# A change to a kernel

A Trainium2 kernel in raw Bass. Each change is traced through the code before it is run; then its result is given, and at the end why.

## The inputs

From the reference program:

~~~python
kernel_name = 'mk_decoder_preln_d4_seqx_r8_2d96be'
~~~

The reference program's inputs, by name, type and shape:

~~~text
x: float32 [4, 256, 256]
ctx_1024: float32 [4, 256, 128]
L0_attn_Wq: float32 [256, 256]
L0_attn_bq: float32 [256]
L0_attn_Wk: float32 [64, 256]
L0_attn_bk: float32 [64]
L0_attn_Wv: float32 [64, 256]
L0_attn_bv: float32 [64]
L0_attn_Wo: float32 [256, 256]
L0_attn_bo: float32 [256]
L0_xattn_in_proj_w: float32 [256, 128]
L0_xattn_conv_w: float32 [256, 1, 4]
L0_xattn_conv_b: float32 [256]
L0_xattn_x_proj_w: float32 [40, 256]
L0_xattn_dt_proj_w: float32 [256, 8]
L0_xattn_dt_proj_b: float32 [256]
L0_xattn_A_log: float32 [256, 16]
L0_xattn_D: float32 [256]
L0_ffn_ln1_w: float32 [256]
L0_ffn_wq: float32 [256, 2048]
L0_ffn_wk: float32 [256, 512]
L0_ffn_wv: float32 [256, 512]
L0_ffn_wo: float32 [2048, 256]
L0_ffn_ln2_w: float32 [256]
L0_ffn_gate_w: float32 [256, 8]
L0_ffn_w1: float32 [8, 256, 1024]
L0_ffn_w2: float32 [8, 1024, 256]
L0_ffn_w3: float32 [8, 256, 1024]
L1_attn_Wq: float32 [256, 256]
L1_attn_bq: float32 [256]
L1_attn_Wk: float32 [256, 256]
L1_attn_bk: float32 [256]
L1_attn_Wv: float32 [256, 256]
L1_attn_bv: float32 [256]
L1_attn_convq_w: float32 [256, 1, 3]
L1_attn_convq_b: float32 [256]
L1_attn_convk_w: float32 [256, 1, 3]
L1_attn_convk_b: float32 [256]
L1_attn_ssm_kernel: float32 [256, 256]
L1_attn_D_skip: float32 [256]
L1_attn_Wo: float32 [256, 256]
L1_attn_bo: float32 [256]
L1_xattn_in_proj_w: float32 [256, 128]
L1_xattn_conv_w: float32 [256, 4]
L1_xattn_conv_b: float32 [256]
L1_xattn_x_proj_w: float32 [40, 256]
L1_xattn_dt_proj_w: float32 [256, 8]
L1_xattn_dt_proj_b: float32 [256]
L1_xattn_A_log: float32 [256, 16]
L1_xattn_D: float32 [256]
L1_ffn_w_gating: float32 [2, 256, 1024]
L1_ffn_w_linear: float32 [1024, 256]
L2_attn_wq: float32 [512, 256]
L2_attn_wk: float32 [128, 256]
L2_attn_wv: float32 [64, 256]
L2_attn_wo: float32 [256, 256]
L2_attn_lambda_q1: float32 [8]
L2_attn_lambda_k1: float32 [8]
L2_attn_lambda_q2: float32 [8]
L2_attn_lambda_k2: float32 [8]
L2_xattn_Wq: float32 [256, 2048]
L2_xattn_Wk: float32 [128, 2048]
L2_xattn_Wv: float32 [128, 2048]
L2_xattn_Wo: float32 [2048, 256]
L2_xattn_gq: float32 [128]
L2_xattn_gk: float32 [128]
L2_ffn_ln1_w: float32 [256]
L2_ffn_ln2_w: float32 [256]
L2_ffn_kv_d_w: float32 [256, 64]
L2_ffn_q_d_w: float32 [256, 64]
L2_ffn_k_u_w: float32 [64, 128]
L2_ffn_v_u_w: float32 [64, 256]
L2_ffn_q_u_w: float32 [64, 128]
L2_ffn_rope_k_w: float32 [256, 128]
L2_ffn_rope_q_w: float32 [64, 128]
L2_ffn_o_w: float32 [256, 256]
L2_ffn_sh_gate: float32 [256, 128]
L2_ffn_sh_up: float32 [256, 128]
L2_ffn_sh_down: float32 [128, 256]
L2_ffn_r_gate: float32 [7, 256, 128]
L2_ffn_r_up: float32 [7, 256, 128]
L2_ffn_r_down: float32 [7, 128, 256]
L2_ffn_router_w: float32 [256, 7]
L2_ffn_router_b: float32 [7]
L3_attn_q_w: float32 [256, 256]
L3_attn_k_w: float32 [16, 256]
L3_attn_v_w: float32 [16, 256]
L3_attn_o_w: float32 [256, 256]
L3_xattn_Wq: float32 [128, 128]
L3_xattn_bq: float32 [128]
L3_xattn_Wk: float32 [128, 128]
L3_xattn_bk: float32 [128]
L3_ffn_gate_w: float32 [256, 768]
L3_ffn_up_w: float32 [256, 768]
L3_ffn_down_w: float32 [768, 256]
L3_ffn_gate_scale: float32 [768]
L3_ffn_up_scale: float32 [768]
L3_ffn_down_scale: float32 [256]
~~~

## The kernel

This version passes the check below. Parts that the changes do not touch are left out, as marked.

~~~python
import math
from contextlib import ExitStack
import numpy as np
import concourse.bass as bass
from concourse import mybir
F32 = mybir.dt.float32
F32R = mybir.dt.float32r
BF16 = mybir.dt.bfloat16
U32 = mybir.dt.uint32
U16 = mybir.dt.uint16
I32 = mybir.dt.int32
ALU = mybir.AluOpType
ACT = mybir.ActivationFunctionType
AX = mybir.AxisListType
P = 128
NB = 4
S = 256
D = 256
DC = 128
NT = NB * S // P
TOK = NB * S
# ... lines 22 to 25 left out
def nc_constants():
# ... lines 27 to 35 left out
    cos = np.concatenate([np.cos(ang), np.cos(ang)], 1).reshape(2, P, 8).transpose(1, 0, 2)
    sin = np.concatenate([-np.sin(ang), np.sin(ang)], 1).reshape(2, P, 8).transpose(1, 0, 2)
# ... lines 38 to 65 left out
def pack_inputs(inp):
# ... lines 67 to 88 left out
    out = {
# ... lines 90 to 106 left out
        "w_l2f": pk("l2f", dict(ln1=col(g[m + "ln1_w"]), ln2=col(g[m + "ln2_w"]), kvd=kt(g[m + "kv_d_w"]), qd=kt(g[m + "q_d_w"]),
                                kvu=np.concatenate([g[m + "k_u_w"], g[m + "v_u_w"]], 1), rk=kt(g[m + "rope_k_w"]),
                                qru=np.concatenate([g[m + "q_u_w"], g[m + "rope_q_w"]], 1), ow=kt(g[m + "o_w"]), rw=kt(g[m + "router_w"]), rb=g[m + "router_b"])),
# ... lines 110 to 137 left out
    def tick(self):
        self.sent += self.step
        return self.h, self.step
# ... lines 141 to 149 left out
        self.ps = ctx.enter_context(nc.psum_tensor("ps", [P, 8, 512], F32))
# ... lines 151 to 156 left out
        self.cos = self.kf[:, 128:144].rearrange("p (q d) -> p q d", q=2)
        self.sin = self.kf[:, 144:160].rearrange("p (q d) -> p q d", q=2)
# ... lines 159 to 169 left out
    def sig(self, name, step=1):
        if name not in self.sigs:
            self.sigs[name] = Sig(self.nc, self.ctx, name, step)
        return self.sigs[name]
# ... lines 174 to 223 left out
class Norm:
# ... lines 225 to 228 left out
    def dve(self, rms, nth=1, half=False):
        k, dve, v = self.k, self.k.dve, self.k.sig("v")
        st, mv, r, dst, src = self.st, self.mv, self.r, self.dst, self.src
        ms, sq, xn = k.sig("mean_square"), k.sig("root"), k.sig("normed")
# ... lines 233 to 252 left out
        for i in range(NT):
            if rms:
                dve.tensor_scalar(dst[:, i, :], src[:, i, :], r[:, i:i + 1], None, ALU.mult).then_inc(*xn.tick())
            else:
                dve.tensor_scalar(dst[:, i, :], src[:, i, :], mv[:, i, 0:1], r[:, i:i + 1],
                                  ALU.subtract, ALU.mult).then_inc(*xn.tick())
# ... lines 259 to 262 left out
class Turned:
# ... lines 264 to 272 left out
    def act(self):
        k, tp, xa = self.k, self.k.sig("turned"), self.k.sig("turned_act")
        for g in (0, 3):
# ... lines 276 to 278 left out
            if self.scale is None:
                k.act.copy(out, k.ps[:, g, :]).then_inc(*xa.tick())
# ... lines 281 to 295 left out
def rope_dve(k, s, o, heads, half, off=0):
    dve, v = k.dve, k.sig("v")
    def tab(t, lo, n):
        return t[:, half, lo:lo + n].unsqueeze(1).to_broadcast([P, heads, n])
    dve.wait_ge(*v.now())
    dve.tensor_tensor(o[:, :, 0:4], s[:, :, off + 4:off + 8], tab(k.sin, 0, 4), ALU.mult).then_inc(*v.tick())
    dve.tensor_tensor(o[:, :, 4:8], s[:, :, off:off + 4], tab(k.sin, 4, 4), ALU.mult).then_inc(*v.tick())
    dve.wait_ge(*v.now())
    dve.tensor_tensor(s[:, :, off:off + 8], s[:, :, off:off + 8], tab(k.cos, 0, 8), ALU.mult).then_inc(*v.tick())
    dve.wait_ge(*v.now())
    dve.tensor_tensor(s[:, :, off:off + 8], s[:, :, off:off + 8], o, ALU.add).then_inc(*v.tick())
def project_pe(k, t, out, xT, w, bias=None):
    n = w.shape[1]
    for c in range(n):
        last = k.pe.matmul(out, xT[:, c, t * P:(t + 1) * P], w[:, c, :], start=c == 0, stop=bias is None and c == n - 1)
    if bias is not None:
        last = k.pe.matmul(out, k.ones[0:1, :], bias, start=False, stop=True)
    last.then_inc(*k.sig("projected").tick())
def out_projection(k, tag, o, wo, acc, bias=None):
    with ExitStack() as cx:
        oT = k.buffers(cx, tag)("oT", [P, 2, TOK])
        turn = Turned(k, oT, o)
        pj, v = k.sig("projected"), k.sig("v")
# ... lines 319 to 326 left out
        def dve():
            for t in range(NT):
                k.dve.wait_ge(*pj(t + 1))
# ... lines 330 to 333 left out
class Scan:
# ... lines 335 to 347 left out
        self.low_ps, self.low_sb, self.bc_ps, self.bc_sb = k.sig("low_ps"), k.sig("low_sb"), k.sig("bc_ps"), k.sig("bc_out")
# ... lines 349 to 361 left out
    def pe_step(self, n, bank, free):
# ... lines 363 to 382 left out
        else:
            d, hf = divmod(n - self.DT[0], 2)
            pe.wait_ge(*self.low_sb(hf + 1))
# ... lines 386 to 389 left out
    def act_step(self, n, bank):
        act, ac = self.k.act, self.chain
        if n in self.INNER:
            d, hf = divmod(n - self.INNER[0], 2)
            act.wait_ge(*self.in_ps(n - self.INNER[0] + 1))
            act.copy(self.xp[:, d, 2 * hf:2 * hf + 2, 3:3 + S], bank.rearrange("p (b s) -> p b s", s=S)).then_inc(*self.in_sb.tick())
# ... lines 396 to 399 left out
        if n in self.LOW:
            hf = n - self.LOW[0]
            act.wait_ge(*self.low_ps(hf + 1))
            act.copy(self.low[:, hf * HALF:(hf + 1) * HALF], bank[0:8, :]).then_inc(*self.low_sb.tick())
# ... lines 404 to 545 left out
    pe, act, dve, ps = k.pe, k.act, k.dve, k.ps
# ... lines 547 to 580 left out
class Ssm:
# ... lines 582 to 589 left out
        self.low_ps, self.low_sb, self.bc_out = k.sig("low_ps"), k.sig("low_sb"), k.sig("blk0", 16)
# ... lines 591 to 606 left out
    def act_inner(self, banks):
        k = self.k
        for d in range(2):
            for hf in range(2):
                k.act.wait_ge(*self.in_ps(2 * d + hf + 1))
                k.act.copy(self.xp[:, d, 2 * hf:2 * hf + 2, 3:3 + S], banks[2 * d + hf].rearrange("p (b s) -> p b s", s=S)).then_inc(*self.in_sb.tick())
# ... lines 613 to 643 left out
    def act_low(self, banks):
        for hf in range(2):
            self.k.act.wait_ge(*self.low_ps(hf + 1))
            self.k.act.copy(self.low[:, hf * HALF:(hf + 1) * HALF], banks[hf][0:40, :]).then_inc(*self.low_sb.tick())
    def sp_rows(self):
        self.k.sp.wait_ge(*self.low_sb(2))
        self.k.sp.dma_start(self.k.bc_rows, self.low[8:40, :]).then_inc(*self.bc_out.tick())
    def pe_dt(self, banks):
        for d in range(2):
            for hf in range(2):
                self.k.pe.wait_ge(*self.low_sb(hf + 1))
# ... lines 655 to 657 left out
    def dve_dt(self, banks):
        for d in range(2):
            t = self.th[:, d].rearrange("p (h b) s -> p h (b s)", h=2)
            self.k.dve.wait_ge(*self.dt_ps(d + 1))
            self.k.dve.tensor_scalar(t, banks[d], self.w["dtb"][:, d:d + 1], None, ALU.add).then_inc(*self.dt_in.tick())
# ... lines 663 to 712 left out
    def sp(self, g):
        k, (i, r) = self.k, (g // 3 + 2, g % 3)
        for i in ([0, 1] if g == 0 else [i] if r == 2 and i < self.STEPS else []):
# ... lines 716 to 723 left out
            k.sp.dma_start(self.bc[:, i % self.RING, :, :], src.to_broadcast([P, 2, HALF])).then_inc(*self.fetched[i % self.RING].tick())
# ... lines 725 to 776 left out
class Heads:
    def __init__(self, H, KV, hd, causal, batches, values):
        self.H, self.KV, self.hd, self.causal, self.NB2, self.values = H, KV, hd, causal, batches, values
        self.R = 32 if 3 * hd + 2 <= 32 else 64
        self.PAR = P // self.R
        self.NJ = H // self.PAR
        self.KS = max(KV, self.PAR)
        self.KJ = self.KS // self.PAR
        self.shared = self.KJ < self.NJ
        self.octets = [(m, half) for m in range(self.NJ // 4) for half in range(self.PAR // 2)]
        self.parts = [(0, 0), (0, 1), (1, None)] if causal else [(0, 0), (0, 1), (1, 0), (1, 1)]
        self.units = [(j, half) for j in range(self.NJ) for half in range(self.PAR // 2)]
    def rows(self, par, n):
        return slice(self.R * par, self.R * par + n)
    def kj(self, j):
        return j * self.KJ // self.NJ
    def value(self, j, par):
        return self.kj(j) * self.PAR + par if self.KV >= self.PAR else 0
def small_attention(k, tag, hs, q, kk, vv, o, scan=None):
    pe, act, dve, pool, sp, ps = k.pe, k.act, k.dve, k.pool, k.sp, k.ps
# ... lines 797 to 822 left out
    uses, place = {"units": [], "others": []}, {}
# ... lines 824 to 841 left out
    def pair(*u):
        banks = ring(*u)
# ... lines 844 to 856 left out
    with ExitStack() as cx:
        sb = k.buffers(cx, tag)
        sq, sk = sb("sq", [P, 2, H, R], F32R), sb("sk", [P, 2, KS, R], F32R)
        QT = [sb(f"QT{i}", [P, NJ, S], F32R) for i in range(3)]
        KT = [sb(f"KT{i}", [P, KJ, S], F32R) for i in range(3)]
# ... lines 862 to 868 left out
        def at_pe():
            def turn(b, i):
                kind, x, m = turns[i]
                st = (sk if kind == "k" else sq)[:, :, :, :].bitcast(F32).rearrange("p t h r -> p t (h r)")
                banks = ring("turn", b, i)
# ... lines 874 to 881 left out
            def unit(b, u):
                z, (j, half) = b % 3, hs.units[u]
                banks = ring("unit", b, u)
# ... lines 885 to 899 left out
            def turn_rows(b):
                banks = ring("rows", b, 0)
# ... lines 902 to 929 left out
            def weigh(O):
                b, (m, half) = O // NO, hs.octets[O % NO]
                banks = pair("weigh", O, 0)
# ... lines 933 to 942 left out
            def back(O):
                banks = pair("back", O, 0)
# ... lines 945 to 973 left out
        def at_act():
            def high(b, is_q):
# ... lines 976 to 979 left out
                act.copy(st[:, :, :, 0:hd], heads_of(src, b, n)).then_inc(*hi_ok.tick())
            def take_turned(b, i):
                kind, x, m = turns[i]
                dst, banks = (KT if kind == "k" else QT)[b % 3], ring("turn", b, i)
# ... lines 984 to 986 left out
                if m == 4:
                    act.copy(dst[:, x:x + 4, :].rearrange("p (a j) s -> p a (j s)", a=2), banks).then_inc(*t_sb.tick())
                else:
                    act.copy(dst[:, x:x + m, :].rearrange("p j s -> p (j s)"), banks[:, 0, 0:m * S]).then_inc(*t_sb.tick())
            def exponent(n):
# ... lines 992 to 995 left out
                banks = ps[:, 4 + 2 * (n % 2):6 + 2 * (n % 2), :]
                if p is None:
                    act.activation(PT[:, O % 2, :, 1, :, P:S], banks.rearrange("p a (j s) -> p a j s", s=P), ACT.Exp, scale=scale).then_inc(*weighed.tick())
                else:
                    act.activation(PT[:, O % 2, :, kt, 2 * p:2 * p + 2, :].rearrange("p a j s -> p a (j s)"), banks, ACT.Exp, scale=scale).then_inc(*weighed.tick())
            def copy_out(O):
# ... lines 1002 to 1004 left out
                act.copy(oT4[:, O % 2, :, :], pair("weigh", O, 0)).then_inc(*copied.tick())
# ... lines 1006 to 1113 left out
def l0_attention(k, scan):
    w, v = k.w["l0a"], k.sig("v")
    pe, act, dve, pool, ps = k.pe, k.act, k.dve, k.pool, k.ps
    pj, cleared, turned_qk, roped = k.sig("projected"), k.sig("cleared"), k.sig("q_taken"), k.sig("v_ready")
    taken = k.sig("kv_taken")
    with ExitStack() as cx:
        sb = k.buffers(cx, "l0a_")
        qk, vv, o = sb("qk", [P, NT, 320]), sb("v", [P, NT, 8, 32]), sb("o", [P, NT, D])
        with ExitStack() as c2:
            s2 = k.buffers(c2, "l0a_")
            xn, xT, rot = s2("xn", [P, NT, D]), s2("xT", [P, 2, TOK]), s2("rot", [P, 4, 40, 8])
# ... lines 1125 to 1148 left out
            def rope(t):
# ... lines 1150 to 1154 left out
                dve.wait_ge(*pj(t + 1))
                if t >= 4:
                    dve.wait_ge(*roped(t - 3))
                dve.tensor_tensor(out, s, table(k.cos, 0, 8), ALU.mult).then_inc(*turned_qk.tick())
                dve.tensor_tensor(r[:, :, 0:4], s[:, :, 4:8], table(k.sin, 0, 4), ALU.mult).then_inc(*turned_qk.tick())
                dve.tensor_tensor(r[:, :, 4:8], s[:, :, 0:4], table(k.sin, 4, 4), ALU.mult).then_inc(*turned_qk.tick())
                dve.tensor_copy(vv[:, t, :, 0:8], src[:, 320:384].rearrange("p (h d) -> p h d", d=8)).then_inc(*taken.tick())
# ... lines 1162 to 1175 left out
            def at_pool():
                scan.pool_pads()
                pool.memset(vv[:, :, :, :], 1.0).then_inc(*cleared.tick())
                for t in range(NT):
                    pool.wait_ge(*turned_qk(3 * t + 3))
                    pool.tensor_tensor(qk[:, t, :], qk[:, t, :], rot[:, t % 4].rearrange("p h d -> p (h d)"), ALU.add).then_inc(*roped.tick())
# ... lines 1182 to 1225 left out
def l0_ffn(k, scan):
    w = k.w["l0f"]
    with ExitStack() as cx:
        sb = k.buffers(cx, "l0f_")
        h, xT = sb("h", [P, NT, D]), sb("xT", [P, 2, TOK])
        with ExitStack() as c2:
            xn = k.buffers(c2, "l0f_")("xn", [P, NT, D])
# ... lines 1233 to 1248 left out
        with ExitStack() as c2:
            xn, slots = k.buffers(c2, "l0f_")("xn2", [P, NT, D]), Slots(k, c2)
            l0f_router(k, h, xT, xn, slots)
            l0f_experts(k, scan, h, xn, slots)
def l0f_attention(k, h, xT, scan):
    pe, act, dve, pool, sp, ps = k.pe, k.act, k.dve, k.pool, k.sp, k.ps
# ... lines 1255 to 1258 left out
    proj, q_sb, k_sb, v_sb = k.sig("projected"), k.sig("q_taken"), k.sig("k_taken"), k.sig("v_ready")
# ... lines 1260 to 1271 left out
    uses, place = [], {}
# ... lines 1273 to 1275 left out
        place[u] = i
# ... lines 1277 to 1291 left out
    with ExitStack() as cx:
# ... lines 1293 to 1300 left out
        def at_pe():
# ... lines 1302 to 1323 left out
            def score(u):
                g, b, p = split(u)
                z, t0 = g % 2, b * S
                if u % 8 == 0:
                    pe.wait_ge(*q_sb(4 * g + 4))
                    pe.wait_ge(*k_sb(2 * g + 2))
# ... lines 1330 to 1350 left out
            def weigh(u):
# ... lines 1352 to 1355 left out
                pe.wait_ge(*v_sb(g + 1))
# ... lines 1357 to 1386 left out
        def at_act():
# ... lines 1388 to 1397 left out
            def take(g, i):
                act.wait_ge(*proj(7 * g + i + 1))
                bank = ring("A", g, i)
                if i < 6:
                    if i == 0 and g >= 2:
                        act.wait_ge(*scored(8 * (g - 1)))
                    act.copy(qT[:, g % 2, i % 3, i // 3 * HALF:(i // 3 + 1) * HALF], bank).then_inc(*q_sb.tick())
                else:
                    if g >= 2:
                        act.wait_ge(*product(8 * (g - 1)))
                    act.copy(vt[:, g % 2].rearrange("p t d -> p (t d)"), bank).then_inc(*v_sb.tick())
            def take_turned(u):
# ... lines 1410 to 1412 left out
                act.copy(pT[:, u % 2, 0, :], ps[:, 4, 0:384]).then_inc(*t_act.tick())
            def take_out(u):
# ... lines 1415 to 1418 left out
                act.copy(oT[:, g % 2, p, b * S:(b + 1) * S], ring("V", u, 0)[:, 0:S]).then_inc(*taken.tick())
            def high(g):
# ... lines 1421 to 1423 left out
                act.copy(wh[:, g % 2, :], slab[:, g % 2, 0:768]).then_inc(*w_hi.tick())
            for hf in range(2):
                act.copy(xh[:, :, hf * HALF:(hf + 1) * HALF], xT[:, :, hf * HALF:(hf + 1) * HALF]).then_inc(*x_hi.tick())
# ... lines 1427 to 1444 left out
        def at_dve():
            def largest(u):
# ... lines 1447 to 1449 left out
                banks, m = ps[:, 2 * (u % 2):2 * (u % 2) + 2, :], neg[:, u % 3, :, :]
                dve.tensor_reduce(m[:, 0, :], banks[:, :, 0:P], AX.X, ALU.max).then_inc(*vc.tick())
                dve.tensor_reduce(m[:, 1, :], banks[:, :, P:P + S], AX.X, ALU.max).then_inc(*vc.tick())
                dve.wait_ge(*vc.now())
                dve.tensor_scalar(m, m, -scale, None, ALU.mult).then_inc(*peaked.tick())
            def take_k(g, i):
# ... lines 1456 to 1458 left out
                dve.tensor_copy(kT[:, g % 2, i // 3 * HALF:(i // 3 + 1) * HALF], ring("A", g, i)).then_inc(*k_sb.tick())
# ... lines 1460 to 1529 left out
class Slots:
# ... lines 1531 to 1535 left out
        self.before, self.again, self.limit, self.block = sb("before", [P, P]), sb("again", [P, 8, NT]), sb("limit", [P, 4]), sb("block", [P, NBLK])
# ... lines 1537 to 1557 left out
    def dve(self, pr):
# ... lines 1559 to 1599 left out
        step(dve.tensor_tensor(s["past"][:, :, :], s["end"][:, :].unsqueeze(1).to_broadcast([P, NBLK, 8]),
                               self.block[:, :].unsqueeze(2).to_broadcast([P, NBLK, 8]), ALU.is_le))
# ... lines 1602 to 1604 left out
def l0f_router(k, h, xT, xn, slots):
    w, v = k.w["l0f"], k.sig("v")
    pe, act, dve = k.pe, k.act, k.dve
    pj, taken, ex = k.sig("projected"), k.sig("q_taken"), k.sig("router_exp")
    with ExitStack() as cx:
        sb = k.buffers(cx, "l0f_")
        pr, mx, sm = sb("pr", [P, NT, 8]), sb("mx", [P, NT]), sb("sm", [P, NT])
        norm, turn = Norm(k, cx, "l0f_rn2", xn, h), Turned(k, xT, xn, w["ln2"])
        def bc(t):
            return t[:, :].unsqueeze(2).to_broadcast([P, NT, 8])
        def at_pe():
            turn.pe(k.sig("normed"))
            turn.wait_tile(pe, 7)
            for t in range(NT):
                project_pe(k, t, k.ps[:, 4, t * 8:(t + 1) * 8], xT, w["gw"])
# ... lines 1620 to 1625 left out
        def at_dve():
            norm.dve(True)
            turn.dve()
            dve.wait_ge(*pj(NT))
# ... lines 1630 to 1645 left out
def l0f_experts(k, scan, h, xn, slots):
    w = k.w["l0f"]
    pe, act, dve, pool, sp, ps = k.pe, k.act, k.dve, k.pool, k.sp, k.ps
# ... lines 1649 to 1661 left out
    with ExitStack() as cx:
# ... lines 1663 to 1671 left out
        def at_pe():
# ... lines 1673 to 1680 left out
            def up(n):
# ... lines 1682 to 1685 left out
                for i, (at, ready, free) in enumerate(((0, up1, relu), (512, up3, gated))):
# ... lines 1687 to 1689 left out
                    for f in range(2):
                        out, fs = bank[:, f * BLOCK:(f + 1) * BLOCK], slice(f * P, (f + 1) * P)
                        for c in range(2):
                            hi, lo = part(wh, n, at, c)[:, fs], part(wl, n, at, c)[:, fs]
                            pe.matmul(out, hi, xh[:, j % 2, c, :], start=c == 0, stop=False)
                            pe.matmul(out, hi, xl[:, j % 2, c, :], start=False, stop=False)
                            last = pe.matmul(out, lo, xh[:, j % 2, c, :], start=False, stop=c == 1)
# ... lines 1697 to 1725 left out
        def at_act():
            def cut(n):
# ... lines 1728 to 1730 left out
                act.copy(wh[:, n % 2, :], raw[:, n % 4, :]).then_inc(*w_hi.tick())
# ... lines 1732 to 1737 left out
            def take_out(j):
# ... lines 1739 to 1741 left out
                act.copy(yb[:, j % 2, :, :].rearrange("p q d -> p (q d)"), ps[:, 4 + j % 2, :]).then_inc(*taken.tick())
# ... lines 1743 to 1789 left out
        def at_pool():
            pool.wait_ge(*k.loaded("clear"))
            for r in range(2):
                for t in range(NT):
                    pool.indirect_dma_start(xs, bass.IndirectOffsetOnAxis(slots.slot[:, r, t:t + 1], 0), xn[:, t, :], None).then_inc(*spread.tick())
# ... lines 1795 to 1853 left out
def l1_attention(k):
    w, v = k.w["l1a"], k.sig("v")
    pe, act, dve, pool, ps = k.pe, k.act, k.dve, k.pool, k.ps
    pj, taken, padded, conv = k.sig("projected"), k.sig("q_taken"), k.sig("cleared"), k.sig("conv")
    turned, kv_sb, f_ps, f_sb, kern_ps, kern_sb = k.sig("turned"), k.sig("kv_taken"), k.sig("freq_ps"), k.sig("freq_sb"), k.sig("kern_ps"), k.sig("kern_sb")
    pre, prod_d, prod_p, y_ps, y_ok = k.sig("pool_chain"), k.sig("prod_dve"), k.sig("prod_pool"), k.sig("y_ps"), k.sig("y_ready")
    with ExitStack() as cx:
        sb = k.buffers(cx, "l1a_")
        dft, q, kv = sb("dft", [P, 4, 2, 256]), sb("q", [P, 2, NB, S]), sb("kv", [P, 2, NB, S])
# ... lines 1863 to 1865 left out
        with ExitStack() as c2:
            s2 = k.buffers(c2, "l1a_")
            xn, xT = s2("xn", [P, NT, D]), s2("xT", [P, 2, TOK])
            qp, kp, vv = s2("qp", [P, 2, NB, 2 + S]), s2("kp", [P, 2, NB, 2 + S]), s2("v", [P, 2, NB, S])
            norm, turn = Norm(k, c2, "l1a_", xn, k.x), Turned(k, xT, xn)
            JOBS = [(n, dst, off, d, hf) for n, dst, off in (("q", qp, 2), ("k", kp, 2), ("v", vv, 0)) for d in range(2) for hf in range(2)]
            def at_pe():
                turn.pe(k.sig("normed"))
                turn.wait_tile(pe, 7)
                for i, (n, dst, off, d, hf) in enumerate(JOBS):
# ... lines 1876 to 1879 left out
                    last.then_inc(*pj.tick())
            def at_act():
                norm.act()
                turn.act()
                for i, (n, dst, off, d, hf) in enumerate(JOBS):
                    act.wait_ge(*pj(i + 1))
                    act.activation(dst[:, d, 2 * hf:2 * hf + 2, off:off + S], ps[:, (4 + i) % 8, :].rearrange("p (b s) -> p b s", s=S),
                                   ACT.Identity, bias=w["b" + n][:, d:d + 1]).then_inc(*taken.tick())
            def at_dve():
# ... lines 1889 to 1891 left out
                for d in range(2):
# ... lines 1893 to 1902 left out
                    dve.tensor_tensor(kv[:, d], kv[:, d], vv[:, d], ALU.mult).then_inc(*v.tick())
# ... lines 1904 to 1909 left out
        with ExitStack() as c2:
            s2 = k.buffers(c2, "l1a_")
            kvT, K = s2("kvT", [P, 2, NB, D]), s2("K", [P, 2, 2, D])
            Xf, Y, tm = s2("Xf", [P, 2, 2, NB, D]), s2("Y", [P, 2, 2, NB, D]), s2("tm", [P, 2, NB, D])
# ... lines 1914 to 1918 left out
            def at_pe():
# ... lines 1920 to 1930 left out
                pe.wait_ge(*kv_sb(4))
# ... lines 1932 to 1945 left out
                for t in range(NT):
                    pe.wait_ge(*y_ok(2 if t < 4 else 4))
                    project_pe(k, t, ps[:, (2 + t) % 8, 0:D], kv[:, :, :, :].rearrange("p d b s -> p d (b s)"), w["wo"], w["bo"])
            def at_act():
                for i, (lt, b0) in enumerate(TURNS):
                    act.wait_ge(*turned(i + 1))
                    act.copy(flat(kvT[:, lt, b0:b0 + 2, :]), ps[:, i, :]).then_inc(*kv_sb.tick())
                for i, (cs, f, hf) in enumerate(FREQ):
                    act.wait_ge(*f_ps(i + 1))
                    act.copy(flat(Xf[:, cs, f, 2 * hf:2 * hf + 2, :]), ps[:, (6 + i) % 8, :]).then_inc(*f_sb.tick())
            def bk(cs, f):
                return K[:, cs, f, :].unsqueeze(1).to_broadcast([P, NB, D])
            def at_dve():
# ... lines 1959 to 1975 left out
                for t in range(NT):
                    dve.wait_ge(*pj(t + 1))
# ... lines 1978 to 1994 left out
        self.k, self.M, self.I, self.limit = k, sb("M", [P, 3, HALF]), sb("I", [P, 3, HALF]), sb("limit", [P, 1])
# ... lines 1996 to 2000 left out
        act, I = self.k.act, self.I[:, slot, :]
# ... lines 2002 to 2005 left out
        act.activation(I, src, ACT.Square, scale=2.0 ** 50).then_inc(*self.sq.tick())
        act.wait_ge(*self.sq(2 * n + 1))
        act.activation(I, I, ACT.Relu, bias=self.limit[:, 0:1]).then_inc(*self.sq.tick())
# ... lines 2009 to 2021 left out
        dve, M, I, v = self.k.dve, self.M[:, slot, :], self.I[:, slot, :], self.k.sig("v")
# ... lines 2023 to 2061 left out
def l1_ffn(k):
    pe, act, dve, pool, ps = k.pe, k.act, k.dve, k.pool, k.ps
# ... lines 2064 to 2067 left out
    with ExitStack() as cx:
# ... lines 2069 to 2071 left out
        w8, x8 = sb("w8", [P, 6144], BF16), sb("x8", [P, 2, TOK], F8)
        act8, ex = sb("act8", [P, 2, 8, HALF], BF16), sb("ex", [P, 2, HALF], BF16)
        quant = Quantise(k, sb)
        with ExitStack() as c2:
            s2 = k.buffers(c2, "l1f_")
            xn, xT = s2("xn", [P, NT, D]), s2("xT", [P, 2, TOK])
            norm, turn = Norm(k, c2, "l1f_", xn, k.x), Turned(k, xT, xn)
# ... lines 2079 to 2122 left out
        def at_act():
            def take(n):
# ... lines 2125 to 2128 left out
                act.copy(gb[:, j, :], ps[:, (2 * n) % 6, :]).then_inc(*g_sb.tick())
# ... lines 2130 to 2134 left out
            def take_out(t):
# ... lines 2136 to 2138 left out
                act.copy(ob[:, t % 2, :], ps[:, 6 + t % 2, 0:D]).then_inc(*o_sb.tick())
# ... lines 2140 to 2188 left out
def l2_attention(k):
    w, v = k.w["l2a"], k.sig("v")
    LI = 0.8 - 0.6 * math.exp(-0.3 * 12)
    pe, act, dve, pool, ps = k.pe, k.act, k.dve, k.pool, k.ps
    pj, q_sb, kv_sb, ones_ok, v_ok = k.sig("projected"), k.sig("q_taken"), k.sig("kv_taken"), k.sig("cleared"), k.sig("v_ready")
    lam_in, lam_ex, lam_sub, lam_ps = k.sig("lam_in"), k.sig("lam_exp"), k.sig("lam_sub"), k.sig("lam_ps")
    with ExitStack() as cx:
        sb = k.buffers(cx, "l2a_")
        qq, kk, vv, oo = sb("q", [P, 2 * NT, D]), sb("k", [P, 2 * NT, 64]), sb("v", [P, NT, 8, 32]), sb("o", [P, 2 * NT, D])
        lam, l1, l2 = sb("lam", [P, 1]), sb("lt", [1, 2, 8]), sb("ls", [1, 2])
        with ExitStack() as c2:
            s2 = k.buffers(c2, "l2a_")
            xn, xT, rot = s2("xn", [P, NT, D]), s2("xT", [P, 2, TOK]), s2("rot", [P, 40, 8])
            norm, turn = Norm(k, c2, "l2a_", xn, k.x), Turned(k, xT, xn)
            q4, k4 = (t[:, :, :].rearrange("p t (h d) -> p t h d", d=8) for t in (qq, kk))
            def at_pe():
                turn.pe(k.sig("normed"))
                pe.wait_ge(*k.loaded("l2a"))
                for t in range(NT):
                    turn.wait_tile(pe, t)
                    project_pe(k, t, ps[:, (4 + t) % 8, :], xT, w["wq"])
                for t in range(NT):
                    pe.wait_ge(*q_sb(2 * t + 2))
                    project_pe(k, t, ps[:, (4 + t) % 8, 0:192], xT, w["wkv"])
                pe.wait_ge(*kv_sb(2))
# ... lines 2214 to 2216 left out
            def at_act():
                norm.act()
                turn.act()
                for t in range(NT):
                    act.wait_ge(*pj(t + 1))
                    act.copy(qq[:, t, :], ps[:, (4 + t) % 8, 0:256]).then_inc(*q_sb.tick())
                    act.copy(qq[:, NT + t, :], ps[:, (4 + t) % 8, 256:512]).then_inc(*q_sb.tick())
                for t in range(NT):
                    act.wait_ge(*pj(NT + t + 1))
                    act.copy(kk[:, t, :], ps[:, (4 + t) % 8, 0:64]).then_inc(*kv_sb.tick())
                    act.copy(kk[:, NT + t, :], ps[:, (4 + t) % 8, 64:128]).then_inc(*kv_sb.tick())
                act.wait_ge(*lam_in(1))
                act.activation(l2[:, :], l2[:, :], ACT.Exp).then_inc(*lam_ex.tick())
            def at_dve():
# ... lines 2231 to 2236 left out
                for t in range(NT):
                    for s in range(2):
                        dve.wait_ge(*q_sb(2 * t + s + 1))
                        rope_dve(k, q4[:, s * NT + t], rot[:, 0:32], 32, t % 2)
                dve.wait_ge(*ones_ok(1))
                for t in range(NT):
                    dve.wait_ge(*kv_sb(2 * t + 2))
                    dve.tensor_copy(vv[:, t, :, 0:8], ps[:, (4 + t) % 8, 128:192].rearrange("p (h d) -> p h d", d=8)).then_inc(*v_ok.tick())
                    for s in range(2):
                        rope_dve(k, k4[:, s * NT + t], rot[:, 32:40], 8, t % 2)
# ... lines 2247 to 2250 left out
            def at_pool():
                pool.memset(vv[:, :, :, :], 1.0).then_inc(*ones_ok.tick())
# ... lines 2253 to 2257 left out
        small_attention(k, "l2a_a_", Heads(32, 8, 8, True, 2 * NB, lambda b, kt: 2 * (b % NB) + kt), qq, kk, vv, oo)
# ... lines 2259 to 2264 left out
def l2_cross(k):
    w, vc = k.w["l2x"], k.sig("v")
    pe, act, dve, pool, sp, ps = k.pe, k.act, k.dve, k.pool, k.sp, k.ps
    hd, H, N = 128, 16, NB * 16
    scale = 1.0 / math.sqrt(hd)
    k_in, q_in, vo_in, c_in = k.sig("slab0", 16), k.sig("slab1", 16), k.sig("out0", 16), k.sig("out1", 16)
    k_ps, k_sb, q_ps, q_sb, q_sq = k.sig("projected"), k.sig("k_taken"), k.sig("q_ps"), k.sig("q_taken"), k.sig("q_squared")
# ... lines 2272 to 2281 left out
    STEPS = [(b, s) for b in range(NB + 1) for s in range(H)]
    uses = [u for b, s in STEPS if b < NB for u in pieces(b, s)]
    place = {u: i for i, u in enumerate(uses)}
    def bank(*u):
        return ps[:, 6 + place[u] % 2, :]
    def bank_free(*u):
        if place[u] < 2:
            return vc(0)
        kind, b, i = uses[place[u] - 2]
        if kind == "keys":
            return k_sb(8 * b + i + 1)
# ... lines 2293 to 2297 left out
    with ExitStack() as cx:
        sb = k.buffers(cx, "l2x_")
        xT, wk, wq, wvo = sb("xT", [P, 2, TOK]), sb("wk", [P, 2048]), sb("wq", [P, 2, 2048]), sb("wvo", [P, H, D])
# ... lines 2301 to 2304 left out
        with ExitStack() as c2:
            xn = k.buffers(c2, "l2x_")("xn", [P, NT, D])
            norm, turn = Norm(k, c2, "l2x_", xn, k.x), Turned(k, xT, xn)
# ... lines 2308 to 2314 left out
        QT, KT = [sb(f"qT{i}", [P, H, S]) for i in range(2)], [sb(f"kT{i}", [P, H, S]) for i in range(2)]
# ... lines 2316 to 2319 left out
        def at_pe():
# ... lines 2321 to 2394 left out
            for it, s in STEPS + [(NB + 1, s) for s in range(4)]:
# ... lines 2396 to 2404 left out
                if it < NB:
                    for u in pieces(it, s):
                        piece(*u)
        def at_act():
# ... lines 2409 to 2416 left out
            def copy_out(n):
# ... lines 2418 to 2420 left out
                act.copy(oT[:, n % 2, :], ps[:, 4, n % 2 * S:(n % 2 + 1) * S]).then_inc(*o_sb.tick())
            def take_queries(b, i):
# ... lines 2423 to 2427 left out
                act.copy(QT[b % 2][:, 2 * i:2 * i + 2, :].rearrange("p h s -> p (h s)"), bank("queries", b, i)).then_inc(*q_sb.tick())
                act.wait_ge(*k_sum(2 * b + i // 4 + 1))
                act.activation(sq[:, 2 * i:2 * i + 2, :].rearrange("p h s -> p (h s)"), bank("queries", b, i), ACT.Square).then_inc(*q_sq.tick())
            def take_out_weights(i):
                act.wait_ge(*vo_ps(i + 1))
                act.copy(wvo[:, 2 * i:2 * i + 2, :].rearrange("p h n -> p (h n)"), bank("outw", 0, i)).then_inc(*vo_sb.tick())
# ... lines 2434 to 2437 left out
            for it, s in STEPS + [(NB + 1, s) for s in range(4)]:
# ... lines 2439 to 2443 left out
                if it < NB:
# ... lines 2445 to 2451 left out
        def at_dve():
# ... lines 2453 to 2470 left out
            def take_keys(b, i):
# ... lines 2472 to 2474 left out
                dve.tensor_copy(Kb[:, i // 4, i % 4 * 4:i % 4 * 4 + 4, :].rearrange("p h d -> p (h d)"), bank("keys", b, i)).then_inc(*k_sb.tick())
# ... lines 2476 to 2478 left out
            def means(b):
                rq, rk = (rs[:, b % 2, y, :, :].rearrange("p t h -> p (t h)") for y in (1, 0))
                dve.wait_ge(*k_sum(2 * b + 2))
                dve.tensor_scalar(rk, rk, 1.0 / hd, EPS, ALU.mult, ALU.add).then_inc(*vc.tick())
# ... lines 2483 to 2491 left out
            def rescale(b, c):
                part = Kb[:, :, 4 * c:4 * c + 4, :]
                dve.tensor_tensor(part, part, rs[:, b % 2, 0, :, 4 * c:4 * c + 4].unsqueeze(3).to_broadcast([P, 2, 4, hd]), ALU.mult).then_inc(*scaled.tick())
# ... lines 2495 to 2504 left out
            for it, s in STEPS + [(NB + 1, s) for s in range(4)]:
# ... lines 2506 to 2508 left out
                if it < NB and s == 12:
# ... lines 2510 to 2515 left out
                if it < NB:
                    todo = pieces(it, s)
                    for kind, b, i in todo:
                        if kind == "keys":
                            take_keys(b, i)
                    if s in (3, 6):
                        key_sums(it, s // 3 - 1)
                    for kind, b, i in todo:
                        if kind == "sums":
                            means(b)
                        elif kind == "turn":
                            take_turned(b, i)
                    if s in (12, 13, 14):
                        rescale(it, s - 11)
                if m >= 4 and (m - 4) % H == H - 1:
                    add((m - 4) // H)
        def at_pool():
            def square(b, i):
                part = Kb[:, i // 2, i % 2 * 8:i % 2 * 8 + 8, :].rearrange("p h d -> p (h d)")
                pool.wait_ge(*k_sb(8 * b + 2 * i + 2))
                if b and i == 0:
                    pool.wait_ge(*sums(b))
                pool.tensor_tensor(sq[:, 4 * i:4 * i + 4, :].rearrange("p h s -> p (h s)"), part, part, ALU.mult).then_inc(*squared.tick())
            def normalise(n):
                pool.wait_ge(*inverse(n + 1))
                pool.tensor_tensor(pr[:, n % 3, :, :], pr[:, n % 3, :, :], rc[:, n % 3, :].unsqueeze(2).to_broadcast([P, 2, S]), ALU.mult).then_inc(*normed.tick())
            for it, s in STEPS:
                m = H * (it - 1) + s
                if m >= 0:
                    normalise(m)
                if it < NB and 1 <= s < 5:
                    square(it, s - 1)
        def at_sp():
            sp.dma_start(wv, k.dram["g_l2x"][:, 6144:8192].rearrange("p (h c) -> p h c", h=H)).then_inc(*vo_in.tick())
            sp.dma_start(wo[:, :, :], k.dram["g_l2x"][:, 8192:12288]).then_inc(*vo_in.tick())
            for s in (k_in, q_in, c_in):
                sp.wait_ge(*s.now())
            sp.wait_ge(*vo_in.now())
        at_pe()
        at_act()
        at_dve()
        at_pool()
        at_sp()
        k.barrier()
def l2_ffn(k):
    w = k.w["l2f"]
# ... lines 2562 to 2581 stand in the diff
                    for z, name in enumerate(("kvd", "qd")):
                        for hf in range(2):
# ... lines 2584 to 2599 stand in the diff
                    turn.act()
                    for i in range(4):
# ... lines 2602 to 2639 stand in the diff
        l2f_experts(k, h, xT, cw)
def l2f_router(k, h, xT, pr, cw):
    w, v = k.w["l2f"], k.sig("v")
    pe, act, dve, ps = k.pe, k.act, k.dve, k.ps
    pj, ex = k.sig("projected"), k.sig("router_exp")
    with ExitStack() as cx:
        xn = k.buffers(cx, "l2f_")("xn2", [P, NT, D])
        norm, turn = Norm(k, cx, "l2f_rn2", xn, h), Turned(k, xT, xn, w["ln2"])
        p7 = pr[:, :, 0:7]
        def at_pe():
            turn.pe(k.sig("normed"))
            turn.wait_tile(pe, 7)
            for t in range(NT):
                project_pe(k, t, ps[:, 4, t * 8:t * 8 + 7], xT, w["rw"], w["rb"])
        def at_act():
            norm.act()
            turn.act()
            act.wait_ge(*pj(NT))
            act.activation(p7, ps[:, 4, 0:64].rearrange("p (t e) -> p t e", e=8)[:, :, 0:7], ACT.Exp, scale=-1.0).then_inc(*ex.tick())
        def at_dve():
            norm.dve(True)
            turn.dve()
            dve.memset(cw[:, :, :], 0.0625).then_inc(*v.tick())
            dve.wait_ge(*ex(1))
            dve.tensor_scalar(p7, p7, 1.0, None, ALU.add).then_inc(*v.tick())
            dve.wait_ge(*v.now())
            dve.reciprocal(p7, p7).then_inc(*v.tick())
            top2_weights(k, "l2f_t2", pr, 7, cx)
            dve.wait_ge(*v.now())
            dve.tensor_scalar(cw[:, :, 1:8], p7, 0.0625, None, ALU.mult)
        at_pe()
        at_act()
        at_dve()
        k.barrier()
def l2f_experts(k, h, xT, cw):
    pe, act, dve, pool, sp, ps, v = k.pe, k.act, k.dve, k.pool, k.sp, k.ps, k.sig("v")
    NE = 8
    ew_in = [k.sig("slab0", 16), k.sig("slab1", 16)]
    up1, up3, ex, gated, hidden, down, added = k.sig("up1"), k.sig("up3"), k.sig("relu"), k.sig("gated"), k.sig("g_hi"), k.sig("down"), k.sig("added")
    with ExitStack() as cx:
        sb = k.buffers(cx, "l2f_")
        ew, hT, sg = sb("ew", [P, 2, 768]), sb("hT", [P, 2, TOK]), sb("sg", [P, 2, HALF])
# ... lines 2682 to 2750 left out
def l3_attention(k):
    w, v = k.w["l3a"], k.sig("v")
    pe, act, dve, pool, ps = k.pe, k.act, k.dve, k.pool, k.ps
    pj, q_sb, ones_ok = k.sig("projected"), k.sig("q_taken"), k.sig("cleared")
    with ExitStack() as cx:
        sb = k.buffers(cx, "l3a_")
        q, kk, vv, o = sb("q", [P, NT, D]), sb("k", [P, NT, 16]), sb("v", [P, NT, 1, 32]), sb("o", [P, NT, D])
        with ExitStack() as c2:
            s2 = k.buffers(c2, "l3a_")
            xn, xT = s2("xn", [P, NT, D]), s2("xT", [P, 2, TOK])
            norm, turn = Norm(k, c2, "l3a_", xn, k.x), Turned(k, xT, xn)
            def at_pe():
                turn.pe(k.sig("normed"))
                pe.wait_ge(*k.loaded("l3a"))
                for t in range(NT):
                    turn.wait_tile(pe, t)
                    project_pe(k, t, ps[:, (4 + t) % 8, 0:288], xT, w["wqkv"])
            def at_act():
                norm.act()
                turn.act()
                for t in range(NT):
                    act.wait_ge(*pj(t + 1))
                    act.copy(q[:, t, :], ps[:, (4 + t) % 8, 0:256]).then_inc(*q_sb.tick())
            def at_dve():
                norm.dve(False)
                turn.dve()
                dve.wait_ge(*ones_ok(1))
                for t in range(NT):
                    dve.wait_ge(*q_sb(t + 1))
                    dve.tensor_copy(kk[:, t, :], ps[:, (4 + t) % 8, 256:272])
                    dve.tensor_copy(vv[:, t, 0, 0:16], ps[:, (4 + t) % 8, 272:288])
            pool.memset(vv[:, :, :, :], 1.0).then_inc(*ones_ok.tick())
# ... lines 2783 to 2786 left out
        small_attention(k, "l3a_a_", Heads(16, 1, 16, False, NB, lambda b, kt: 2 * b + kt), q, kk, vv, o)
        out_projection(k, "l3a_", o, w["wo"], k.x)
def l3_cross(k):
    w, v = k.w["l3x"], k.sig("v")
    pe, act, dve, ps = k.pe, k.act, k.dve, k.ps
    pj, qk_sb, e_ps, neg, ex, prob = k.sig("projected"), k.sig("q_taken"), k.sig("scored"), k.sig("unit_max"), k.sig("weighed"), k.sig("prob_sums")
    p_ps, p_act, p_dve, o_ps = k.sig("stack_turned"), k.sig("stack_act"), k.sig("stack_dve"), k.sig("out_ps")
    with ExitStack() as cx:
        sb = k.buffers(cx, "l3x_")
        xn, xT, qk = sb("xn", [P, NT, D]), sb("xT", [P, 2, TOK]), sb("qk", [P, 2, TOK])
        at, aT, mx, sm = sb("at", [P, NT, D]), sb("aT", [P, 2, TOK]), sb("mx", [P, NT]), sb("sm", [P, NT])
        norm, turn = Norm(k, cx, "l3x_", xn, k.x), Turned(k, xT, xn)
        def at_pe():
            pe.wait_ge(*k.loaded("l3x"))
            for z, n in enumerate(("wq", "wk")):
                for hf in range(2):
                    pe.matmul(ps[:, 2 * z + hf, :], w[n], k.ctxT[:, hf * HALF:(hf + 1) * HALF], start=True, stop=True).then_inc(*pj.tick())
            pe.wait_ge(*qk_sb(4))
            for t in range(NT):
                b = t // 2
                pe.matmul(ps[:, (4 + t) % 8, 0:S], qk[:, 0, t * P:(t + 1) * P], qk[:, 1, b * S:(b + 1) * S], start=True, stop=True).then_inc(*e_ps.tick())
# ... lines 2808 to 2822 left out
        def at_act():
            norm.act()
            for i in range(4):
                z, hf = i // 2, i % 2
                act.wait_ge(*pj(i + 1))
                act.activation(qk[:, z, hf * HALF:(hf + 1) * HALF], ps[:, i, :], ACT.Identity, bias=w["bq" if z == 0 else "bk"]).then_inc(*qk_sb.tick())
# ... lines 2829 to 2832 left out
            for g in (0, 3):
                c, t0 = QUARTERS[g]
                act.wait_ge(*p_ps(g + 1))
                act.copy(aT[:, c, t0 * P:(t0 + 4) * P], ps[:, 4 + g, :]).then_inc(*p_act.tick())
# ... lines 2837 to 2860 left out
def l3_ffn(k):
    pe, act, dve, pool, ps, v = k.pe, k.act, k.dve, k.pool, k.ps, k.sig("v")
# ... lines 2863 to 2866 left out
    with ExitStack() as cx:
# ... lines 2868 to 2871 left out
        w8, xh, xl = sb("w8", [P, NW], F32R), sb("xTh", [P, 2, TOK], F32R), sb("xTl", [P, 2, TOK], F32R)
        hf_, hh, hl = sb("hT", [P, 2, HALF]), sb("hTh", [P, 6, TOK], F32R), sb("hTl", [P, 6, TOK], F32R)
        sdb, sgh = sb("sdb", [P, D]), sb("sgh", [P, 6])
        quant = Quantise(k, sb)
        M, I = quant.M, quant.I
        with ExitStack() as c2:
            xn = k.buffers(c2, "l3f_")("xn", [P, NT, D])
            norm, turn = Norm(k, c2, "l3f_", xn, k.x), Turned(k, None, xn)
            def high(eng, g):
# ... lines 2881 to 2883 left out
                (act.copy if eng is act else dve.tensor_copy)(out, ps[:, g, :]).then_inc(*(x_hi if eng is act else v).tick())
# ... lines 2885 to 2938 left out
        def at_act():
            def high_part(n):
                act.wait_ge(*hidden(n + 1))
                act.copy(part(hh, n), hf_[:, n % 2, :]).then_inc(*h_hi.tick())
# ... lines 2943 to 3015 left out
def kernel(**inputs):
# ... lines 3017 to 3028 left out
    return _np.ascontiguousarray(_np.asarray(got).reshape(P, NT, D).transpose(1, 0, 2)).reshape(NB, S, D)
~~~

## The check

Each version is built for the chip and then run in the instruction-level simulator with its race detector on. The run must end, and the outputs must be finite and agree with the reference within bounds. A version can fail by a data race, a semaphore race, a deadlock, NaN or inf, wrong values, a read of memory that it has not written, or a refusal by the build. The simulator fills memory that was never written with NaN and refuses most reads of bytes that still belong to an earlier tile.

## Change 1, to the kernel above

~~~diff
--- before.py
+++ after.py
@@ -2562,20 +2562,22 @@
     pe, act, dve, pool, sp, ps, v = k.pe, k.act, k.dve, k.pool, k.sp, k.ps, k.sig("v")
     normed, pj = k.sig("normed"), k.sig("projected")
     low_ps, low_sb, q_sb, k_sb, kv_sb, ones_ok = k.sig("low_ps"), k.sig("low_sb"), k.sig("q_taken"), k.sig("k_taken"), k.sig("kv_taken"), k.sig("cleared")
-    v_sb = k.sig("v_ready")
+    v_sb, rotated = k.sig("v_ready"), k.sig("rotated")
     with ExitStack() as cx:
         sb = k.buffers(cx, "l2f_")
         h, xT = sb("h", [P, NT, D]), sb("xT", [P, 2, TOK])
         with ExitStack() as c1:
             s1 = k.buffers(c1, "l2f_")
-            q, kk, vv, o = s1("q", [P, NT, D]), s1("k", [P, NT, D]), s1("v", [P, NT, 16, 32]), s1("o", [P, NT, D])
-            k4, q4 = (t[:, :, :].rearrange("p t (h d) -> p t h d", d=16) for t in (kk, q))
+            qk, vv, o = s1("qk", [P, 2, NT, D]), s1("v", [P, NT, 16, 32]), s1("o", [P, NT, D])
+            qk5 = qk[:, :, :, :].rearrange("p z t (h d) -> p t z h d", d=16)
             with ExitStack() as c2:
                 s2 = k.buffers(c2, "l2f_")
-                xn, lo, rot = s2("xn", [P, NT, D]), s2("lo", [64, 2, TOK]), s2("rot", [P, 16, 8])
+                xn, lo, rot = s2("xn", [P, NT, D]), s2("lo", [64, 2, TOK]), s2("rot", [P, 2, 32, 8])
                 ln, rn, turn = Norm(k, c2, "l2f_ln", h, k.x), Norm(k, c2, "l2f_rn", xn, h), Turned(k, xT, xn, w["ln1"])
                 def heads(t, n):
                     return t.rearrange("p (h d) -> p h d", d=n)
+                def banks(t):
+                    return ps[:, 2 * t % 8, :], ps[:, (2 * t + 1) % 8, :]
                 def at_pe():
                     turn.pe(lambda n: normed(8 + n))
                     turn.wait_tile(pe, 7)
@@ -2584,16 +2586,18 @@
                             for c in range(2):
                                 last = pe.matmul(ps[0:64, 4 + 2 * z + hf, :], w[name][:, c, :], xT[:, c, hf * HALF:(hf + 1) * HALF], start=c == 0, stop=c == 1)
                             last.then_inc(*low_ps.tick())
+                    pe.wait_ge(*low_sb(4))
                     for t in range(NT):
-                        if t == 0:
-                            pe.wait_ge(*low_sb(4))
-                        project_pe(k, t, ps[:, t, 0:256], lo[:, 1:2, :], w["qru"].unsqueeze(1))
-                    for t in range(NT):
-                        pe.wait_ge(*q_sb(2 * t + 2))
-                        project_pe(k, t, ps[:, t, 0:128], xT, w["rk"])
-                    for t in range(NT):
-                        pe.wait_ge(*k_sb(t + 1))
-                        project_pe(k, t, ps[:, t, 0:384], lo[:, 0:1, :], w["kvu"].unsqueeze(1))
+                        rope_ps, kv_ps = banks(t)
+                        if t >= 4:
+                            pe.wait_ge(*q_sb(t - 3))
+                            pe.wait_ge(*k_sb(3 * (t - 3)))
+                        project_pe(k, t, rope_ps[:, 0:256], lo[:, 1:2, :], w["qru"].unsqueeze(1))
+                        project_pe(k, t, rope_ps[:, 256:384], xT, w["rk"])
+                        if t >= 4:
+                            pe.wait_ge(*kv_sb(t - 3))
+                            pe.wait_ge(*v_sb(t - 3))
+                        project_pe(k, t, kv_ps[:, 0:384], lo[:, 0:1, :], w["kvu"].unsqueeze(1))
                 def at_act():
                     ln.act(1)
                     rn.act(2)
@@ -2602,38 +2606,41 @@
                         act.wait_ge(*low_ps(i + 1))
                         act.copy(lo[:, i // 2, i % 2 * HALF:(i % 2 + 1) * HALF], ps[0:64, 4 + i, :]).then_inc(*low_sb.tick())
                     for t in range(NT):
-                        act.wait_ge(*pj(t + 1))
-                        act.copy(q4[:, t, :, 0:8], heads(ps[:, t, 0:128], 8)).then_inc(*q_sb.tick())
-                        act.copy(q4[:, t, :, 8:16], heads(ps[:, t, 128:256], 8)).then_inc(*q_sb.tick())
-                    for t in range(NT):
-                        act.wait_ge(*pj(NT + t + 1))
-                        act.copy(k4[:, t, :, 8:16], heads(ps[:, t, 0:128], 8)).then_inc(*k_sb.tick())
-                    for t in range(NT):
-                        act.wait_ge(*pj(2 * NT + t + 1))
-                        act.copy(k4[:, t, :, 0:8], heads(ps[:, t, 0:128], 8)).then_inc(*kv_sb.tick())
+                        act.wait_ge(*pj(3 * t + 2))
+                        act.copy(qk5[:, t, 0, :, 0:8], heads(banks(t)[0][:, 0:128], 8)).then_inc(*q_sb.tick())
+                        act.wait_ge(*pj(3 * t + 3))
+                        act.copy(qk5[:, t, 1, :, 0:8], heads(banks(t)[1][:, 0:128], 8)).then_inc(*kv_sb.tick())
                 def at_dve():
                     ln.dve(False, 1)
                     dve.wait_ge(*normed(8))
                     rn.dve(True, 2)
                     turn.dve()
-                    for t in range(NT):
-                        dve.wait_ge(*q_sb(2 * t + 2))
-                        rope_dve(k, q4[:, t], rot[:, :, :], 16, t % 2, 8)
-                    for t in range(NT):
-                        dve.wait_ge(*k_sb(t + 1))
-                        rope_dve(k, k4[:, t], rot[:, :, :], 16, t % 2, 8)
                     dve.wait_ge(*ones_ok(1))
                     for t in range(NT):
-                        dve.wait_ge(*kv_sb(t + 1))
-                        dve.tensor_copy(vv[:, t, :, 0:16], heads(ps[:, t, 128:384], 16)).then_inc(*v_sb.tick())
+                        s, r = heads(banks(t)[0][:, 128:384], 8), rot[:, t % 2]
+                        cosine = k.cos[:, t % 2, 0:8].unsqueeze(1).unsqueeze(1).to_broadcast([P, 2, 16, 8])
+                        def sine(lo):
+                            return k.sin[:, t % 2, lo:lo + 4].unsqueeze(1).to_broadcast([P, 32, 4])
+                        dve.wait_ge(*pj(3 * t + 2))
+                        if t >= 2:
+                            dve.wait_ge(*rotated(t - 1))
+                        dve.tensor_tensor(qk5[:, t, :, :, 8:16], s.rearrange("p (z h) d -> p z h d", z=2), cosine, ALU.mult).then_inc(*k_sb.tick())
+                        dve.tensor_tensor(r[:, :, 0:4], s[:, :, 4:8], sine(0), ALU.mult).then_inc(*k_sb.tick())
+                        dve.tensor_tensor(r[:, :, 4:8], s[:, :, 0:4], sine(4), ALU.mult).then_inc(*k_sb.tick())
+                        dve.wait_ge(*pj(3 * t + 3))
+                        dve.tensor_copy(vv[:, t, :, 0:16], heads(banks(t)[1][:, 128:384], 16)).then_inc(*v_sb.tick())
                 for e in (pe, act, dve):
                     e.wait_ge(*k.loaded("l2f"))
                 pool.memset(vv[:, :, :, :], 1.0).then_inc(*ones_ok.tick())
+                for t in range(NT):
+                    place = qk5[:, t, :, :, 8:16]
+                    pool.wait_ge(*k_sb(3 * t + 3))
+                    pool.tensor_tensor(place, place, rot[:, t % 2].rearrange("p (z h) d -> p z h d", z=2), ALU.add).then_inc(*rotated.tick())
                 at_pe()
                 at_act()
                 at_dve()
                 k.barrier()
-            small_attention(k, "l2f_a_", Heads(16, 16, 16, True, NB, lambda b, kt: 2 * b + kt), q, kk, vv, o)
+            small_attention(k, "l2f_a_", Heads(16, 16, 16, True, NB, lambda b, kt: 2 * b + kt), qk[:, 0], qk[:, 1], vv, o)
             out_projection(k, "l2f_", o, w["ow"], h)
         pr, cw = sb("pr", [P, NT, 8]), sb("cw", [P, NT, 8])
         l2f_router(k, h, xT, pr, cw)
~~~

### Trace

1. The hunks in order.
- `rotated` is a new signal.
- `q`, `kk` become `qk` [P, 2, NT, D] with the view `qk5`. `rot` grows from [P,16,8] to [P,2,32,8]. `banks(t)` names PSUM banks 2t%8 and (2t+1)%8.
- PE runs one loop of three projections per tile. It waits on `low_sb(4)` once, and from t=4 on `q_sb`, `k_sb`, `kv_sb` and `v_sb`.
- ACT makes two copies per tile, after `pj(3t+2)` and `pj(3t+3)`.
- DVE drops `rope_dve`. It makes three products and the value copy per tile, after the same `pj` counts.
- Pool adds `rot` into `qk`.
- `small_attention` receives `qk[:, 0]` and `qk[:, 1]`.

2. `rotated`, `k_sb`, `v_sb`: do the counts match the increments? PE ticks `pj` once per `project_pe`, so tile t gives 3t+1 (q), 3t+2 (k rope) and 3t+3 (kv). ACT gives one `q_sb` and one `kv_sb` per tile. DVE gives three `k_sb` and one `v_sb`. Pool gives one `rotated`. Printed code calls `pj(t + 1)` after all of PE's ticks have been emitted, so a call counts from a phase base. Emitting the Pool loop ahead of `at_dve` therefore does no harm.

3. `qk` layout. `qk5[:, t, z, h, d]` steps NT*D per z and 16 per h. `qru` is packed as `q_u_w` then `rope_q_w`, so rope bank columns 0:128 are the plain q part, 128:256 rotary q, and 256:384 rotary k from `rk`. `heads(...[:, 128:384], 8)` gives 32 heads, split into z=0 for q and z=1 for k, as `qk[:, 0]` and `qk[:, 1]` expect. In the kv bank, 0:128 is k and 128:384 is v, as before. Every q/k element is written: 0:8 by ACT, 8:16 by DVE and then Pool.

4. Rotation arithmetic. The old helper formed s*cos + o, with o[0:4] = s[4:8]*sin[0:4] and o[4:8] = s[0:4]*sin[4:8]. The new products have the same terms with the same half t%2, and Pool adds them. The values agree.

5. Operand shapes. The cosine is [P,8], twice unsqueezed and broadcast to [P,2,16,8]. The output and `place` have three free dimensions that do not merge. Is that too many for `tensor_tensor`? `rescale` in the passing kernel already uses [P,2,4,hd] with a broadcast whose free dimensions do not merge, so the form is accepted on DVE. DVE has one PSUM input and one SBUF input. Pool's add touches only `qk` and `rot`, both in SBUF. These are legal.

6. `rot` slots. t=0 writes slot 0 and t=1 slot 1. t=2 waits `rotated(1)`, which is Pool's add of tile 0. t=4 waits `rotated(3)`, covering tile 2. t=7 waits `rotated(6)`, covering tile 5. Pool waits `k_sb(3t+3)`: 3 at t=0, 15 at t=4 and 24 at t=7, so all three products have landed. The in-place add is elementwise on one instruction, and its output is not read by Pool again. No hazard remains there.

7. PSUM reuse by PE. Tiles 0 to 3 take banks 0/1, 2/3, 4/5 and 6/7. Banks 4 to 7 held the low projections, and `low_sb(4)` closes their reads. The turn used banks 0 to 3 and `turn.wait_tile(pe, 7)` precedes everything; its body is left out, but the old code began bank 0 behind the same wait. At t=4, bank 0 waits `q_sb(1)` and `k_sb(3)`, and bank 1 waits `kv_sb(1)` and `v_sb(1)`. At t=7 the waits are `q_sb(4)`, `k_sb(12)`, `kv_sb(4)` and `v_sb(4)`, which are all reads of tile 3. Matching.

8. Two groups in one bank. The `rk` projection starts at columns 256:384 after the 0:256 group has stopped. A start clears written-bits, not data, and nothing accumulates onto the first group again. Readers wait for `pj(3t+2)`, after both, so no PE write meets a reader of the rope bank. The kv write goes to the other bank.

9. Two readers of one bank. At t=0, ACT executes `act.wait_ge(*pj(3 * t + 2))`, value 2, then copies `banks(t)[0][:, 0:128]`, which is bank 0. DVE executes `dve.wait_ge(*pj(3 * t + 2))`, also 2, then multiplies `s`, bank 0 columns 128:384. Is there any wait between them? ACT does not wait on `k_sb`, and DVE waits on neither `q_sb` nor anything else from ACT in this loop. DVE's `ones_ok(1)` comes from an early memset, and `rotated` comes from Pool, which waits only on DVE. Both engines cover 128 partitions, so all quadrants coincide. The Trainium skill's PSUM page says a ScalarE read beside a VectorE read of one bank and quadrant raises `PSUM_COLLISION`, even at disjoint columns, and returns wrong data.

10. The same holds for the kv bank. ACT copies `banks(t)[1][:, 0:128]` after `pj(3 * t + 3)`, and DVE copies `[:, 128:384]` after the same count. At t=0 this is bank 1 at count 3, and at t=4 bank 1 at count 15. At t=7 it is bank 7 at count 24. PE's reuse waits order both readers before the next write, but never one reader before the other.

11. What the removed lines did. The old value copy stood behind `dve.wait_ge(*kv_sb(t + 1))`, ACT's own copy out of that bank. `l3_attention` likewise has DVE wait on `q_sb(t + 1)` before columns 256:288, and `l2_attention` waits on `kv_sb(2 * t + 2)` before 128:192. The old waits kept the two readers of a bank apart. The new code has lost that wait and put nothing equivalent in its place.

12. Remaining places. Deadlock: PE at t waits on work of t-4, DVE on Pool's t-2, and Pool on DVE's t, so there is no cycle. Space: `rot` grows by 1536 bytes per partition while `qk` equals `q` plus `kk`; the total cannot be formed. `heads_of` and the barrier are left out. The attention inputs are now slices, and the printed indexing on slices such as `rot[:, t % 4]` shows that such views work.

13. Weighing. Numbers, counts, buffers and reuse waits all hold. The one fault is the unordered pair of ACT and DVE reads in bank 0 at the first tile, repeated in every bank. Both start on the same `pj` count, so overlap is nearly certain. The doubt is whether the simulator's detector counts read against read as a bank conflict. The forecast is a PSUM bank conflict, reported as a data race; failing that, the version would pass.

Verdict before the run: it fails with a data race (chance of passing: 35 in 100).

### Result

The version failed with a data race.

~~~text
PsumBankConflict: PSUM bank conflict (core 0): Activation READ(ps) and the earlier DVE READ(ps) both use PSUM bank 0, partitions 0-31, and nothing orders them: the earlier instruction is DVE instruction #2433 and engine Activation is only synchronized with DVE instructions through #2430.
Prior Instruction I-22528 : DVE TensorTensor out=[dt.float32@l2f_rot_set+4:[[512, 128], [8, 32], [1, 4]]] in=[dt.float32@ps_set+128:[[4096, 128], [8, 32], [1, 4]], dt.float32@kf_set+148:[[880, 128], [0, 32], [1, 4]]] op=AluOpType.mult  update:S[s_k_taken]++1
Current Instruction I-22424 : ACT TensorCopy wait:S[s_projected]>=158 out=[dt.float32@l2f_qk_set:[[4096, 128], [16, 16], [1, 8]]] in=[dt.float32@ps_set:[[4096, 128], [1, 128]]]  update:S[s_q_taken]++1
~~~

## Trying a fix

Steps 9 and 10 found this fault. The message pairs ACT's copy of bank 0 columns 0:128 after `s_projected` with DVE instruction #2433, the `sine(4)` product from column 128 at t=0; Activation is synchronized only through DVE #2430. The kv bank needs the same order.

~~~diff
--- before.py
+++ after.py
@@ -2622,5 +2622,5 @@
                         def sine(lo):
                             return k.sin[:, t % 2, lo:lo + 4].unsqueeze(1).to_broadcast([P, 32, 4])
-                        dve.wait_ge(*pj(3 * t + 2))
+                        dve.wait_ge(*q_sb(t + 1))
                         if t >= 2:
                             dve.wait_ge(*rotated(t - 1))
@@ -2628,5 +2628,5 @@
                         dve.tensor_tensor(r[:, :, 0:4], s[:, :, 4:8], sine(0), ALU.mult).then_inc(*k_sb.tick())
                         dve.tensor_tensor(r[:, :, 4:8], s[:, :, 0:4], sine(4), ALU.mult).then_inc(*k_sb.tick())
-                        dve.wait_ge(*pj(3 * t + 3))
+                        dve.wait_ge(*kv_sb(t + 1))
                         dve.tensor_copy(vv[:, t, :, 0:16], heads(banks(t)[1][:, 128:384], 16)).then_inc(*v_sb.tick())
                 for e in (pe, act, dve):
~~~

ACT ticks `q_sb` and `kv_sb` once per tile, each after its own `pj` wait, so the new DVE waits imply the projections and put ACT's read first in both banks. PE's existing waits keep the next write behind both readers. ACT waits on nothing from DVE in the same tile, so no cycle forms. Space is unchanged. The remaining risk is a hidden fault at the left-out barrier or in `small_attention`, which likely handles Pool's adds and the slices. Chance of passing: 90 in 100.

The patched version passed the check.

The run confirms that `q_sb(t + 1)` and `kv_sb(t + 1)` order both pairs and that no second fault was hidden; the patched version was not run on a chip. It cures the fault and keeps the fused loop and Pool's add. It gives up the overlap of the two engines' reads within one bank. No run tested the kv hunk alone. The forecast's remarks on the barrier and `small_attention` guessed at left-out lines.

## Why change 1 failed

The deciding rule is in the Trainium skill's PSUM page: ScalarE and VectorE reads of one bank and quadrant collide even at disjoint columns, raise `PSUM_COLLISION` and mostly return wrong data. A chip would be harmed whenever the reads overlap (not run). Before the change only ACT read the q and rope-k results from PSUM, and the value copy stood behind `kv_sb(t + 1)`.

The trace in hindsight. The forecast was right, and for the right cause. Step 9 decided it, and step 10 found the second pair; recounted, t=4 is bank 1 at 15 and t=7 bank 7 at 24.

The `rotated`, `k_sb` and bank-reuse numbers of steps 6 and 7 also recount correctly. Step 2 inferred the signal's phase base from use, since the class body is partly left out. Step 7 relied on the unseen body of `turn.wait_tile`.

The failing run settles step 13's doubt: the checker does count a read against a read. The patched version's pass supports the counts, layout and space that steps 2 to 7 and 12 left standing.

To carry over. When work on a matmul result is split between ScalarE and VectorE, list the readers of each PSUM bank and quadrant and look for a wait between them. A shared wait on the producer does not order them, and disjoint columns do not help.
